# A change to a kernel

A Trainium2 kernel in Tile. Each change is traced through the code before it is run; then its result is given, and at the end why.

## The inputs

From the reference program:

~~~python
kernel_name = 'mk_macaron_d1_jaxref_r8_0ca6c4'
~~~

The reference program's inputs, by name, type and shape:

~~~text
L0_attn_x: float32 [8, 512, 128]
L0_attn_Wq: float32 [128, 128]
L0_attn_bq: float32 [128]
L0_attn_Wk: float32 [128, 128]
L0_attn_bk: float32 [128]
L0_attn_Wv: float32 [128, 128]
L0_attn_bv: float32 [128]
L0_attn_gamma: float32 [128]
L0_attn_beta: float32 [128]
L0_ffn_ln_gamma: float32 [128]
L0_ffn_ln_beta: float32 [128]
L0_ffn_router_w: float32 [8, 128]
L0_ffn_gate_up_w: float32 [8, 768, 128]
L0_ffn_down_w: float32 [8, 128, 384]
L0_ffn_shared_gate_up_w: float32 [256, 128]
L0_ffn_shared_down_w: float32 [128, 128]
~~~

## The kernel

This version passes the check below.

~~~python
from contextlib import ExitStack
import concourse.bass as bass
import concourse.tile as tile
from concourse import mybir
from concourse.masks import make_identity
from concourse._compat import with_exitstack
F32 = mybir.dt.float32
F16 = mybir.dt.float16
U32 = mybir.dt.uint32
I32 = mybir.dt.int32
AF = mybir.ActivationFunctionType
ALU = mybir.AluOpType
AX = mybir.AxisListType
P = 128
H = 128
NB = 8
W = 4
NE = 8
NF = 3
FF = NF * P
EW = 3 * FF
TOPK = 32
EPS = 1e-5
NEG_SLOPE = 0.01
TINY = 2.0**-126
TAKEN = -3.0e38
NG = 2
GB = NB // NG
GW = GB * W
GT = GW * P
NT = 2 * GT // P + NE - 1
NTP = (NT + 3) // 4 * 4
CH = 4
LAG = 0
EACH = 3
LEAD = 0
@with_exitstack
def kernel_body(
    ctx: ExitStack,
    tc: tile.TileContext,
    x: bass.AP,
    wqkvT: bass.AP,
    bqk: bass.AP,
    bv: bass.AP,
    attn_gamma: bass.AP,
    attn_beta: bass.AP,
    ffn_gb: bass.AP,
    router_wT: bass.AP,
    expert_w: bass.AP,
    sh_gate_upT: bass.AP,
    sh_downT: bass.AP,
    out: bass.AP,
):
    nc = tc.nc
    x_t = x.rearrange("b (w p) h -> b p w h", p=P)
    out_t = out.rearrange("b (w p) h -> b p w h", p=P)
    const = ctx.enter_context(tc.tile_pool(name="const", bufs=1))
    wts = ctx.enter_context(tc.tile_pool(name="wts", bufs=1))
    xpool = ctx.enter_context(tc.tile_pool(name="xpool", bufs=NB))
    grp = ctx.enter_context(tc.tile_pool(name="grp", bufs=2))
    one = ctx.enter_context(tc.tile_pool(name="one", bufs=1))
    front = ctx.enter_context(tc.tile_pool(name="front", bufs=GB))
    attn = ctx.enter_context(tc.tile_pool(name="attn", bufs=GB))
    work = ctx.enter_context(tc.tile_pool(name="work", bufs=2))
    small = ctx.enter_context(tc.tile_pool(name="small", bufs=2 * GB))
    hid = ctx.enter_context(tc.tile_pool(name="hid", bufs=3))
    gat = ctx.enter_context(tc.tile_pool(name="gat", bufs=4))
    ps_gu = ctx.enter_context(tc.tile_pool(name="ps_gu", bufs=3, space=bass.MemoryType.PSUM))
    ps_t = ctx.enter_context(tc.tile_pool(name="ps_t", bufs=1, space=bass.MemoryType.PSUM))
    ps_y = ctx.enter_context(tc.tile_pool(name="ps_y", bufs=1, space=bass.MemoryType.PSUM))
    ps_m = ctx.enter_context(tc.tile_pool(name="ps_m", bufs=3, space=bass.MemoryType.PSUM))
    dram = ctx.enter_context(tc.tile_pool(name="dram", bufs=1, space=bass.MemoryType.DRAM))
    xs = [xpool.tile([P, W, H], F32, tag="x", name=f"x_{b}") for b in range(NB)]
    for b in range(GB):
        nc.sync.dma_start(xs[b], x_t[b])
    gb = const.tile([P, 2], F32, tag="gb", name="gb")
    nc.sync.dma_start(gb, ffn_gb)
    rwT = const.tile([P, NE], F32, tag="rwT", name="rwT")
    nc.sync.dma_start(rwT, router_wT)
    gus = wts.tile([P, 2, P], F32, tag="gus", name="gu_sh")
    nc.sync.dma_start(gus, sh_gate_upT.rearrange("h (c f) -> h c f", f=P))
    dns = wts.tile([P, H], F32, tag="dns", name="dn_sh")
    nc.sync.dma_start(dns, sh_downT)
    for b in range(GB, NB):
        nc.sync.dma_start(xs[b], x_t[b])
    ew = wts.tile([P, NE * EW], F32, tag="ew", name="ew")
    for e in range(NE):
        nc.sync.dma_start(ew[:, e * EW : (e + 1) * EW], expert_w[e])
    wqkv = const.tile([P, 3, H], F32, tag="wqkv", name="wqkv")
    nc.sync.dma_start(wqkv, wqkvT.rearrange("t h o -> h t o"))
    bqk_sb = const.tile([P, 2], F32, tag="bqk", name="bqk_sb")
    nc.sync.dma_start(bqk_sb, bqk)
    bv_sb = const.tile([P, 1, H], F32, tag="bv", name="bv_sb")
    nc.sync.dma_start(bv_sb[:, 0, :], bv.to_broadcast([P, H]))
    ga_sb = const.tile([P, 1, H], F32, tag="ga", name="ga_sb")
    nc.sync.dma_start(ga_sb[:, 0, :], attn_gamma.to_broadcast([P, H]))
    be_sb = const.tile([P, 1, H], F32, tag="be", name="be_sb")
    nc.sync.dma_start(be_sb[:, 0, :], attn_beta.to_broadcast([P, H]))
    ident = const.tile([P, P], F32, tag="ident", name="ident")
    make_identity(nc, ident)
    mhalf = const.tile([P, GW], F32, tag="mhalf", name="mhalf")
    nc.gpsimd.memset(mhalf, -0.5)
    ones = const.tile([P, P], F32, tag="ones", name="ones")
    nc.gpsimd.memset(ones, 1.0)
    before = const.tile([P, P], F32, tag="before", name="before")
    nc.gpsimd.memset(before, 1.0)
    nc.gpsimd.affine_select(
        before, before, [[1, P]], ALU.is_gt, 0.0, base=0, channel_multiplier=-1
    )
    tri = const.tile([P, NE, NE], F32, tag="tri", name="tri")
    nc.gpsimd.memset(tri, 1.0)
    nc.gpsimd.affine_select(
        tri, tri, [[1, NE], [-1, NE]], ALU.is_ge, 0.0, base=0, channel_multiplier=0
    )
    zero = const.tile([1, H], F32, tag="zero", name="zero")
    nc.gpsimd.memset(zero, 0.0)
    def iota(name, shape, pattern, base=0, channel_multiplier=0, dtype=F32):
        t = const.tile(shape, dtype, tag=name, name=name)
        nc.gpsimd.iota(
            t, pattern, base=base, channel_multiplier=channel_multiplier,
            allow_small_or_imprecise_dtypes=True,
        )
        return t
    rev8 = iota("rev8", [P, 1, NE], [[0, 1], [-1, NE]], base=NE)
    lane = iota("lane", [P, 1, P], [[0, 1], [1, P]])
    tno = iota("tno", [P, 1, NTP], [[0, 1], [1, NTP]])
    fills = iota("fills", [P, 1, GW], [[0, 1], [P, GW]])
    toks = const.tile([P, 2, GW, 1], F16, tag="toks", name="toks")
    for k in range(2):
        sign = 1 - 2 * k
        nc.gpsimd.iota(
            toks[:, k], [[sign * P, GW], [0, 1]], base=sign, channel_multiplier=sign,
            allow_small_or_imprecise_dtypes=True,
        )
    PAD = GW // 2
    csum = []
    for i in range(2):
        t = const.tile([P, PAD + GW, NE], F32, tag=f"cs{i}", name=f"csum_{i}")
        nc.gpsimd.memset(t[:, 0:PAD, :], 0.0)
        csum.append(t)
    def stats(src, name):
        st = small.tile([P, W, 6], F32, tag="st", name=f"st{name}")
        mv = small.tile([P, W, 2], F32, tag="mv", name=f"mv{name}")
        for w in range(W):
            nc.vector.bn_stats(st[:, w, :], src[:, w, :])
        for w in range(W):
            nc.vector.bn_aggr(mv[:, w, :], st[:, w, :])
        return mv
    def scales(mv, name, factor=1.0, eps=EPS):
        ve = small.tile([P, W], F32, tag="ve", name=f"ve{name}")
        nc.gpsimd.tensor_scalar(ve, mv[:, :, 1], factor, eps, ALU.mult, ALU.add)
        rstd = small.tile([P, W], F32, tag="rstd", name=f"rstd{name}")
        nc.gpsimd.tensor_tensor(rstd, ve, mhalf[:, 0:W], ALU.pow)
        return rstd
    def shifts(mv, rstd, name):
        nb = small.tile([P, W], F32, tag="nb", name=f"nb{name}")
        nc.vector.scalar_tensor_tensor(nb, mv[:, :, 0], -1.0, rstd, ALU.mult, ALU.mult)
        return nb
    def normalize(dst, src, mv, rstd):
        for w in range(W):
            nc.vector.tensor_scalar(
                dst[:, w, :], src[:, w, :], mv[:, w, 0:1], rstd[:, w : w + 1],
                ALU.subtract, ALU.mult,
            )
    def normalize_act(dst, src, rstd, nb):
        for w in range(W):
            nc.scalar.activation(
                dst[:, w, :], src[:, w, :], AF.Identity,
                bias=nb[:, w : w + 1], scale=rstd[:, w : w + 1],
            )
    def transposed(src, name, n=W):
        tp = ps_m.tile([P, W, P], F32, tag="m", name=name)
        for w in range(n):
            nc.tensor.transpose(tp[:, w, :], src[:, w, :], ident)
        return tp
    routed = {}
    class Routing:
        pass
    def begin(key, g):
        r = routed[key, g] = Routing()
        r.rows = dram.tile([1 + GT, H], F32, tag=f"n{key}{g}", name=f"rows_{key}_{g}")
        r.ys = dram.tile([1 + 2 * GT, H], F32, tag=f"y{key}{g}", name=f"ys_{key}_{g}")
        nc.sync.dma_start(r.rows[0:1, :], zero)
        r.lgs = grp.tile([P, GW, NE], F32, tag="lgs", name=f"lgs_{key}_{g}")
        r.nT = {}
    def norm(key, b, on_act):
        g, i = divmod(b, GB)
        r = routed[key, g]
        xb = xs[b]
        nm = f"_{key}_{b}"
        mv = stats(xb, nm)
        yield
        rstd = scales(mv, nm, 1.0 + EPS, EPS * EPS)
        n = front.tile([P, W, H], F32, tag="n1", name=f"n1_{key}_{b}")
        if on_act:
            normalize_act(n, xb, rstd, shifts(mv, rstd, nm))
        else:
            normalize(n, xb, mv, rstd)
        rows_t = r.rows[1 : 1 + GT, :].rearrange("(b w p) h -> b p w h", p=P, w=W)
        nc.sync.dma_start(rows_t[i], n)
        yield
        tp = transposed(n, f"nTp_{key}_{b}")
        nT = r.nT[b] = front.tile([P, W, P], F32, tag="nT", name=f"nT_{key}_{b}")
        nc.scalar.activation(nT, tp, AF.Identity, bias=gb[:, 1:2], scale=gb[:, 0:1])
        yield
        lg = ps_m.tile([P, W, P], F32, tag="m", name=f"lg_{key}_{b}")
        for w in range(W):
            nc.tensor.matmul(lg[:, w, 0:NE], nT[:, w, :], rwT, start=True, stop=True)
        nc.vector.tensor_copy(r.lgs[:, i * W : (i + 1) * W, :], lg[:, :, 0:NE])
        yield
    def shared(key, b):
        g = b // GB
        xb, nT = xs[b], routed[key, g].nT[b]
        pg = ps_gu.tile([P, W, P], F32, tag="gu", name=f"pgs_{key}_{b}")
        nc.tensor.matmul(pg, gus[:, 0, :], nT, start=True, stop=True)
        pu = ps_gu.tile([P, W, P], F32, tag="gu", name=f"pus_{key}_{b}")
        nc.tensor.matmul(pu, gus[:, 1, :], nT, start=True, stop=True)
        s = work.tile([P, W, P], F32, tag="ss", name=f"ss_{key}_{b}")
        nc.scalar.activation(s, pg, AF.Silu)
        nc.vector.tensor_tensor(s, pu, s, ALU.mult)
        yield
        ysh = ps_m.tile([P, W, H], F32, tag="m", name=f"ysh_{key}_{b}")
        for w in range(W):
            nc.tensor.matmul(ysh[:, w, :], s[:, w, :], dns, start=True, stop=True)
        nc.vector.tensor_tensor(xb, ysh, xb, ALU.add)
        yield
    def route(key, g):
        r = routed[key, g]
        lgs = r.lgs
        full = [P, GW, NE]
        def big(tag):
            return one.tile(full, F32, tag=tag, name=f"{tag}_{key}_{g}")
        def col(tag):
            return one.tile([P, GW, 1], F32, tag=tag, name=f"{tag}_{key}_{g}")
        mx, sm, m0, m1, i0 = (col(t) for t in ("mx", "sm", "m0", "m1", "i0"))
        pr, eq, o0, o1 = (big(t) for t in ("pr", "eq", "o0", "o1"))
        nc.vector.tensor_reduce(mx[:, :, 0], lgs, AX.X, ALU.max)
        nc.vector.tensor_tensor(pr, lgs, mx.to_broadcast(full), ALU.subtract)
        nc.scalar.activation(pr, pr, AF.Exp)
        nc.vector.tensor_reduce(sm[:, :, 0], pr, AX.X, ALU.add)
        nc.vector.reciprocal(sm, sm)
        nc.vector.tensor_tensor(pr, pr, sm.to_broadcast(full), ALU.mult)
        nc.vector.scalar_tensor_tensor(pr, pr, TINY, pr, ALU.is_ge, ALU.mult)
        yield
        def first(o, m):
            nc.vector.tensor_reduce(m[:, :, 0], pr, AX.X, ALU.max)
            nc.vector.tensor_tensor(eq, pr, m.to_broadcast(full), ALU.is_equal)
            nc.vector.tensor_tensor(eq, eq, rev8.to_broadcast(full), ALU.mult)
            nc.vector.tensor_reduce(i0[:, :, 0], eq, AX.X, ALU.max)
            nc.vector.tensor_tensor(
                o, rev8.to_broadcast(full), i0.to_broadcast(full), ALU.is_equal
            )
        first(o0, m0)
        nc.vector.scalar_tensor_tensor(pr, o0, -4.0, pr, ALU.mult, ALU.add)
        yield
        first(o1, m1)
        yield
        a, c = csum
        own = big("own")
        nc.vector.tensor_tensor(own, o0, o1, ALU.add)
        nc.vector.tensor_copy(a[:, PAD:, :], own)
        step = 1
        while step < GW:
            nc.vector.tensor_tensor(
                c[:, PAD:, :], a[:, PAD:, :], a[:, PAD - step : PAD + GW - step, :], ALU.add
            )
            a, c = c, a
            step *= 2
        rank = ps_m.tile([P, W, P], F32, tag="m", name=f"rank_{key}_{g}")
        rank = rank.rearrange("p a b -> p (a b)")[:, 0 : (GW + 1) * NE]
        rank = rank.rearrange("p (w e) -> p w e", e=NE)
        nc.tensor.matmul(rank, ones, a[:, PAD - 1 :, :], start=True, stop=False)
        nc.tensor.matmul(rank[:, 0:GW, :], before, own, start=False, stop=True)
        yield
        cmp = one.tile([P, NE, GW], F32, tag="cmp", name=f"cmp_{key}_{g}")
        cnt = one.tile([P, NE, 1], F32, tag="cnt", name=f"cnt_{key}_{g}")
        nc.vector.tensor_copy(cnt[:, :, 0], rank[:, GW, :])
        nc.vector.tensor_tensor(
            cmp, cnt.to_broadcast([P, NE, GW]), fills.to_broadcast([P, NE, GW]), ALU.is_gt
        )
        tiles = one.tile([P, 1, NE], F32, tag="tiles", name=f"tiles_{key}_{g}")
        nc.vector.tensor_reduce(tiles[:, 0, :], cmp, AX.X, ALU.add)
        upto = one.tile([P, NE, NE], F32, tag="upto", name=f"upto_{key}_{g}")
        nc.vector.tensor_tensor(upto, tri, tiles.to_broadcast([P, NE, NE]), ALU.mult)
        end = one.tile([P, 1, NE], F32, tag="end", name=f"end_{key}_{g}")
        nc.vector.tensor_reduce(end[:, 0, :], upto, AX.X, ALU.add)
        base = one.tile([P, 1, NE], F32, tag="base", name=f"base_{key}_{g}")
        nc.vector.tensor_tensor(base, end, tiles, ALU.subtract)
        nc.vector.tensor_scalar(base, base, float(P), None, ALU.mult)
        yield
        at = big("at")
        nc.vector.tensor_tensor(at, rank[:, 0:GW, :], base.to_broadcast(full), ALU.add)
        posf = one.tile([P, 2, GW], F32, tag="posf", name=f"posf_{key}_{g}")
        for k, o in ((0, o0), (1, o1)):
            nc.vector.tensor_tensor(eq, o, at, ALU.mult)
            nc.vector.tensor_reduce(posf[:, k, :], eq, AX.X, ALU.add)
        pos = one.tile([P, 2 * GW, 1], U32, tag="pos", name=f"pos_{key}_{g}")
        nc.vector.tensor_copy(pos[:, :, 0], posf.rearrange("p k w -> p (k w)"))
        lo = one.tile([P, 2 * GW, 1], U32, tag="lo", name=f"lo_{key}_{g}")
        nc.vector.tensor_scalar(lo, pos, P - 1, None, ALU.bitwise_and)
        hi = one.tile([P, 2 * GW, 1], U32, tag="hi", name=f"hi_{key}_{g}")
        nc.vector.tensor_scalar(hi, pos, 7, None, ALU.logical_shift_right)
        yield
        hot = one.tile([P, 2 * GW, NTP], F16, tag="hot", name=f"hot_{key}_{g}")
        nc.vector.tensor_tensor(
            hot, tno.to_broadcast([P, 2 * GW, NTP]), hi.to_broadcast([P, 2 * GW, NTP]),
            ALU.is_equal,
        )
        for k in range(2):
            h = hot[:, k * GW : (k + 1) * GW, :]
            nc.vector.tensor_tensor(h, h, toks[:, k].to_broadcast([P, GW, NTP]), ALU.mult)
        yield
        inv = ps_m.tile([P, W, P], F32, tag="m", name=f"inv_{key}_{g}")
        inv = inv.rearrange("p a b -> p (a b)")[:, 0:NTP]
        part = 8
        for q in range(0, 2 * GW, part):
            lanes = work.tile([P, part, P], F16, tag="lanes", name=f"lanes_{key}_{g}_{q}")
            nc.vector.tensor_tensor(
                lanes, lane.to_broadcast([P, part, P]),
                lo[:, q : q + part, :].to_broadcast([P, part, P]), ALU.is_equal,
            )
            for j in range(part):
                i = q + j
                nc.tensor.matmul(
                    inv, lanes[:, j, :], hot[:, i, :], start=(i == 0), stop=(i == 2 * GW - 1)
                )
            yield
        r.src = grp.tile([P, NTP], U32, tag="src", name=f"src_{key}_{g}")
        signed = one.tile([P, NTP], F32, tag="signed", name=f"signed_{key}_{g}")
        nc.vector.tensor_copy(signed, inv)
        nc.vector.scalar_tensor_tensor(r.src, signed, -1.0, signed, ALU.mult, ALU.max)
        whose = one.tile([P, NTP, NE], F32, tag="whose", name=f"whose_{key}_{g}")
        nc.vector.tensor_tensor(
            whose, end.to_broadcast([P, NTP, NE]),
            tno.rearrange("p o t -> p t o").to_broadcast([P, NTP, NE]), ALU.is_le,
        )
        ex = one.tile([P, NTP], F32, tag="ex", name=f"ex_{key}_{g}")
        nc.vector.tensor_reduce(ex, whose, AX.X, ALU.add)
        r.off = grp.tile([P, NTP], I32, tag="off", name=f"off_{key}_{g}")
        nc.vector.tensor_scalar(r.off, ex, float(NE - 1), float(EW), ALU.min, ALU.mult)
        second = one.tile([P, NTP], F32, tag="second", name=f"second_{key}_{g}")
        nc.vector.tensor_scalar(second, signed, 0.0, float(GT), ALU.is_lt, ALU.mult)
        r.dst = grp.tile([P, NTP], U32, tag="dst", name=f"dst_{key}_{g}")
        nc.vector.tensor_tensor(r.dst, r.src, second, ALU.add)
        th = col("th")
        nc.vector.tensor_tensor(th, m0, m1, ALU.subtract)
        nc.scalar.activation(th, th, AF.Tanh, scale=0.5)
        r.gates = grp.tile([P, 2, GW], F32, tag="gates", name=f"gates_{key}_{g}")
        nc.vector.tensor_scalar(r.gates[:, 0, :], th[:, :, 0], 0.25, 0.25, ALU.mult, ALU.add)
        nc.vector.tensor_scalar(r.gates[:, 1, :], th[:, :, 0], -0.25, 0.25, ALU.mult, ALU.add)
        yield
    def experts(key, g):
        r = routed[key, g]
        r.written = []
        got, offs, hs, ys = {}, {}, {}, {}
        def fetch(c):
            n = min(CH, NT - c * CH)
            xg = gat.tile([P, CH, H], F32, tag="xg", name=f"xg_{key}_{g}_{c}")
            for j in range(n):
                t = c * CH + j
                nc.gpsimd.indirect_dma_start(
                    xg[:, j, :], None, r.rows,
                    bass.IndirectOffsetOnAxis(ap=r.src[:, t : t + 1], axis=0),
                )
            got[c] = xg, n
        def turn(c):
            xg, n = got[c]
            tp = transposed(xg, f"xTp_{key}_{g}_{c}", n)
            xT = gat.tile([P, CH, P], F32, tag="xT", name=f"xT_{key}_{g}_{c}")
            nc.scalar.activation(
                xT[:, 0:n, :], tp[:, 0:n, :], AF.Identity, bias=gb[:, 1:2], scale=gb[:, 0:1]
            )
            _, vals = nc.values_load_multi_w_load_instructions(
                r.off[0:1, c * CH : c * CH + CH], engines=[mybir.EngineType.PE],
                min_val=0, max_val=(NE - 1) * EW,
                skip_runtime_bounds_check_because="clamped to the last expert's offset",
            )
            for j in range(n):
                offs[c * CH + j] = vals[j]
            got[c] = xT, n
        def up(t):
            xT = got[t // CH][0][:, t % CH, :]
            o = offs[t]
            pg = ps_gu.tile([P, FF], F32, tag="gu", name=f"pg_{key}_{g}_{t}")
            nc.tensor.matmul(pg, xT, ew[:, bass.ds(o, FF)], start=True, stop=True)
            pu = ps_gu.tile([P, FF], F32, tag="gu", name=f"pu_{key}_{g}_{t}")
            nc.tensor.matmul(pu, xT, ew[:, bass.ds(o + FF, FF)], start=True, stop=True)
            s = hid.tile([P, NF, P], F32, tag="s", name=f"s_{key}_{g}_{t}")
            sf = s.rearrange("p f t -> p (f t)")
            nc.scalar.activation(sf, pg, AF.Silu)
            nc.vector.tensor_tensor(sf, pu, sf, ALU.mult)
            hs[t] = s
        def flip(t):
            s = hs[t]
            tp = ps_t.tile([P, NF, P], F32, tag="t", name=f"hTp_{key}_{g}_{t}")
            for f in range(NF):
                nc.tensor.transpose(tp[:, f, :], s[:, f, :], ident)
            hT = hid.tile([P, NF, P], F32, tag="hT", name=f"hT_{key}_{g}_{t}")
            nc.scalar.copy(hT, tp)
            hs[t] = hT
        def down(t):
            hT, o = hs.pop(t), offs[t]
            c, j = divmod(t, CH)
            if j == 0:
                ys[c] = ps_y.tile([P, CH, H], F32, tag="y", name=f"y_{key}_{g}_{c}")
            y = ys[c]
            for f in range(NF):
                nc.tensor.matmul(
                    y[:, j, :], hT[:, f, :], ew[:, bass.ds(o + 2 * FF + f * H, H)],
                    start=(f == 0), stop=(f == NF - 1),
                )
            if j == CH - 1 or t == NT - 1:
                yb = gat.tile([P, CH, H], F32, tag="yb", name=f"yb_{key}_{g}_{c}")
                nc.scalar.copy(yb[:, 0 : j + 1, :], y[:, 0 : j + 1, :])
                for i in range(j + 1):
                    u = c * CH + i
                    put = nc.gpsimd.indirect_dma_start(
                        r.ys, bass.IndirectOffsetOnAxis(ap=r.dst[:, u : u + 1], axis=0),
                        yb[:, i, :], None,
                    )
                    r.written.append(put)
        chunks = (NT + CH - 1) // CH
        ahead = 3
        for c in range(min(ahead, chunks)):
            fetch(c)
        for t in range(NT + 2):
            if t < NT:
                if t % CH == 0:
                    c = t // CH
                    turn(c)
                    if c + ahead < chunks:
                        fetch(c + ahead)
                up(t)
            if 0 <= t - 1 < NT:
                flip(t - 1)
            if 0 <= t - 2 < NT:
                down(t - 2)
            yield
    def combine(key, b):
        g, i = divmod(b, GB)
        r = routed[key, g]
        xb = xs[b]
        yg = gat.tile([P, 2, W, H], F32, tag="yg", name=f"yg_{key}_{b}")
        ys_t = r.ys[1 : 1 + 2 * GT, :].rearrange("(k b w p) h -> b k p w h", k=2, p=P, w=W)
        for k in range(2):
            nc.sync.dma_start(yg[:, k], ys_t[i, k])
        yield
        for w in range(W):
            for k in range(2):
                q = i * W + w
                nc.vector.scalar_tensor_tensor(
                    xb[:, w, :], yg[:, k, w, :], r.gates[:, k, q : q + 1], xb[:, w, :],
                    ALU.mult, ALU.add,
                )
        yield
    def attention(b):
        xb = xs[b]
        h = attn.tile([P, W, H], F32, tag="h", name=f"ha_{b}")
        mv = stats(xb, f"_a_{b}")
        yield
        rstd = scales(mv, f"_a_{b}")
        normalize_act(h, xb, rstd, shifts(mv, rstd, f"_a_{b}"))
        nc.gpsimd.tensor_tensor(xb, xb, be_sb.to_broadcast([P, W, H]), ALU.add)
        yield
        tp = transposed(h, f"hTp_{b}")
        hT = attn.tile([P, W, P], F32, tag="a0", name=f"haT_{b}")
        nc.scalar.copy(hT, tp)
        yield
        qkT = []
        for i, s in enumerate("qk"):
            pq = ps_m.tile([P, W, P], F32, tag="m", name=f"p{s}_{b}")
            nc.tensor.matmul(pq, wqkv[:, i, :], hT, start=True, stop=True)
            t = attn.tile([P, W, P], F32, tag=f"a{i + 1}", name=f"{s}T_{b}")
            nc.scalar.activation(t, pq, AF.Identity, bias=bqk_sb[:, i : i + 1])
            qkT.append(t)
        yield
        psc = ps_m.tile([P, W, P], F32, tag="m", name=f"psc_{b}")
        for w in range(W):
            nc.tensor.matmul(psc[:, w, :], qkT[0][:, w, :], qkT[1][:, w, :], start=True, stop=True)
        sc = attn.tile([P, W, P], F32, tag="sc", name=f"sc_{b}")
        nc.scalar.activation(sc, psc, AF.Copy, scale=float(H) ** -0.5)
        yield
        pv = ps_m.tile([P, W, H], F32, tag="m", name=f"pv_{b}")
        for w in range(W):
            nc.tensor.matmul(pv[:, w, :], hT[:, w, :], wqkv[:, 2, :], start=True, stop=True)
        v = attn.tile([P, W, H], F32, tag="v", name=f"v_{b}")
        nc.vector.tensor_tensor(v, pv, bv_sb.to_broadcast([P, W, H]), ALU.add)
        yield
        tk = attn.tile([P, W, P], F32, tag="a0", name=f"tk_{b}")
        src = sc
        for r in range(TOPK // 8):
            m8 = small.tile([P, W, 8], F32, tag="am8", name=f"am8_{b}_{r}")
            for w in range(W):
                nc.vector.max(m8[:, w, :], src[:, w, :])
            if r == 0:
                nm = small.tile([P, W], F32, tag="nm", name=f"nm_{b}")
                nc.vector.tensor_scalar(nm, m8[:, :, 0], -1.0, None, ALU.mult)
            yield
            for w in range(W):
                nc.vector.match_replace(tk[:, w, :], m8[:, w, :], src[:, w, :], TAKEN)
            if r == 0:
                for w in range(W):
                    nc.scalar.activation(
                        sc[:, w, :], sc[:, w, :], AF.Exp, bias=nm[:, w : w + 1]
                    )
            src = tk
            yield
        nc.vector.scalar_tensor_tensor(sc, tk, TAKEN, sc, ALU.is_equal, ALU.mult)
        rs = small.tile([P, W, 1], F32, tag="rs", name=f"rs_{b}")
        nc.vector.tensor_reduce(rs[:, :, 0], sc, AX.X, ALU.add)
        nc.vector.reciprocal(rs, rs)
        yield
        tp = transposed(sc, f"pTp_{b}")
        pT = attn.tile([P, W, P], F32, tag="a1", name=f"pT_{b}")
        nc.scalar.copy(pT, tp)
        yield
        po = ps_m.tile([P, W, H], F32, tag="m", name=f"po_{b}")
        for w in range(W):
            nc.tensor.matmul(po[:, w, :], pT[:, w, :], v[:, w, :], start=True, stop=True)
        o = attn.tile([P, W, H], F32, tag="a2", name=f"o_{b}")
        for w in range(W):
            nc.scalar.activation(
                o[:, w, :], po[:, w, :], AF.Copy, scale=rs[:, w, :]
            )
        nc.vector.scalar_tensor_tensor(o, o, NEG_SLOPE, o, ALU.mult, ALU.max)
        nc.gpsimd.tensor_tensor(o, o, h, ALU.add)
        yield
        mv = stats(o, f"_o_{b}")
        yield
        rstd = scales(mv, f"_o_{b}")
        normalize_act(o, o, rstd, shifts(mv, rstd, f"_o_{b}"))
        nc.gpsimd.tensor_tensor(o, o, ga_sb.to_broadcast([P, W, H]), ALU.mult)
        nc.vector.tensor_tensor(xb, xb, o, ALU.add)
        yield
    def chain(*gens):
        for g in gens:
            yield from g
    def together(gens, lag=0):
        gens, n = list(gens), 0
        live = dict(enumerate(gens))
        while live:
            for i in list(live):
                if n >= i * lag:
                    try:
                        next(live[i])
                    except StopIteration:
                        del live[i]
                        continue
                    yield
            n += 1
    def side(main, beside, each, lead=0):
        for _ in range(lead):
            next(beside, None)
        for _ in main:
            for _ in range(each):
                next(beside, None)
        for _ in beside:
            pass
    def blocks(g):
        return range(g * GB, (g + 1) * GB)
    def run(gen):
        for _ in gen:
            pass
    def per_block(b):
        return chain(combine(0, b), attention(b), norm(1, b, True), shared(1, b))
    def between(g):
        begin(1, g)
        return chain(together((per_block(b) for b in blocks(g)), LAG), route(1, g))
    def finish(g):
        for b in blocks(g):
            yield from combine(1, b)
            nc.sync.dma_start(out_t[b], xs[b])
    for g in range(NG):
        begin(0, g)
    run(together(norm(0, b, False) for b in blocks(0)))
    run(route(0, 0))
    nc.gpsimd.tensor_scalar(dns, dns, 0.5, None, ALU.mult)
    run(together(shared(0, b) for b in blocks(0)))
    run(together((chain(norm(0, b, False), shared(0, b)) for b in blocks(1)), 1))
    side(experts(0, 0), route(0, 1), 1)
    side(experts(0, 1), between(0), EACH, LEAD)
    side(experts(1, 0), between(1), EACH, LEAD)
    side(experts(1, 1), finish(0), 1)
    run(finish(1))
def kernel(**inputs):
    import numpy as np
    import concourse.bacc as bacc
    from concourse.bass_utils import run_bass_kernel_spmd
    a = {k: np.asarray(v) for k, v in inputs.items()}
    down = a["L0_ffn_down_w"].transpose(0, 2, 1).reshape(NE, NF, P, H).transpose(0, 2, 1, 3)
    arrays = {
        "x": a["L0_attn_x"],
        "wqkvT": np.stack([a["L0_attn_Wq"].T, a["L0_attn_Wk"].T, a["L0_attn_Wv"].T]),
        "bqk": np.stack([a["L0_attn_bq"], a["L0_attn_bk"]], axis=1),
        "bv": a["L0_attn_bv"][None],
        "attn_gamma": a["L0_attn_gamma"][None],
        "attn_beta": a["L0_attn_beta"][None],
        "ffn_gb": np.stack([a["L0_ffn_ln_gamma"], a["L0_ffn_ln_beta"]], axis=1),
        "router_wT": a["L0_ffn_router_w"].T,
        "expert_w": np.concatenate(
            [a["L0_ffn_gate_up_w"].transpose(0, 2, 1), down.reshape(NE, P, NF * H)], axis=2
        ),
        "sh_gate_upT": a["L0_ffn_shared_gate_up_w"].T,
        "sh_downT": a["L0_ffn_shared_down_w"].T,
    }
    arrays = {f"in_{k}": np.ascontiguousarray(v) for k, v in arrays.items()}
    nc = bacc.Bacc("TRN2", target_bir_lowering=False, num_devices=1)
    args = [
        nc.dram_tensor(k, v.shape, mybir.dt.from_np(v.dtype), kind="ExternalInput").ap()
        for k, v in arrays.items()
    ]
    out = nc.dram_tensor("out_x", a["L0_attn_x"].shape, F32, kind="ExternalOutput").ap()
    with tile.TileContext(nc) as tc:
        kernel_body(tc, *args, out)
    r = run_bass_kernel_spmd(nc, [arrays], core_ids=[0])
    return r.results[0]["out_x"]
~~~

## The check

Each version is built for the chip and then run in the instruction-level simulator with its race detector on. The run must end, and the outputs must be finite and agree with the reference within bounds. A version can fail by a data race, a semaphore race, a deadlock, NaN or inf, wrong values, a read of memory that it has not written, or a refusal by the build. The simulator fills memory that was never written with NaN and refuses most reads of bytes that still belong to an earlier tile. Tile gives a tile its slot at its first write; tiles of one tag take their slots in the order in which the code first writes them, while other ready work may be reordered; a deadlock over slots is found when the kernel is built. The race detector takes semaphore waits and drains, with what follows from them, as order. Queue order serves between TensorE's matmuls and transposes, except in the row-tile case below; on another engine it does not order a compute instruction's write after an earlier compute instruction's read, whatever the distance. It also counts as data races, when nothing orders them, two engines on one PSUM bank and 32-partition quadrant, reads included; two matmuls from different row tiles of one tiling mode into one bank and quadrant; and two Pool instructions in which different Q7 cores both read or both write the same 16 partitions, the cores being counted from each operand's start partition. A wait on an engine's compute instruction covers its earlier compute instructions. Most reads of SBUF or PSUM bytes last written under another tensor's name are refused, padding included.

## Change 1, to the kernel above

~~~diff
--- before.py
+++ after.py
@@ -132,6 +132,7 @@
             toks[:, k], [[sign * P, GW], [0, 1]], base=sign, channel_multiplier=sign,
             allow_small_or_imprecise_dtypes=True,
         )
+    spare = iota("spare", [P, NTP], [[P, NTP]], base=1 + 2 * GT, channel_multiplier=1)
     PAD = GW // 2
     csum = []
     for i in range(2):
@@ -179,7 +180,7 @@
     def begin(key, g):
         r = routed[key, g] = Routing()
         r.rows = dram.tile([1 + GT, H], F32, tag=f"n{key}{g}", name=f"rows_{key}_{g}")
-        r.ys = dram.tile([1 + 2 * GT, H], F32, tag=f"y{key}{g}", name=f"ys_{key}_{g}")
+        r.ys = dram.tile([1 + 2 * GT + NTP * P, H], F32, tag=f"y{key}{g}", name=f"ys_{key}_{g}")
         nc.sync.dma_start(r.rows[0:1, :], zero)
         r.lgs = grp.tile([P, GW, NE], F32, tag="lgs", name=f"lgs_{key}_{g}")
         r.nT = {}
@@ -341,7 +342,10 @@
         second = one.tile([P, NTP], F32, tag="second", name=f"second_{key}_{g}")
         nc.vector.tensor_scalar(second, signed, 0.0, float(GT), ALU.is_lt, ALU.mult)
         r.dst = grp.tile([P, NTP], U32, tag="dst", name=f"dst_{key}_{g}")
-        nc.vector.tensor_tensor(r.dst, r.src, second, ALU.add)
+        nc.vector.tensor_tensor(second, second, r.src, ALU.add)
+        nobody = one.tile([P, NTP], F32, tag="nobody", name=f"nobody_{key}_{g}")
+        nc.vector.scalar_tensor_tensor(nobody, signed, 0.0, spare, ALU.is_equal, ALU.mult)
+        nc.vector.tensor_tensor(r.dst, second, nobody, ALU.add)
         th = col("th")
         nc.vector.tensor_tensor(th, m0, m1, ALU.subtract)
         nc.scalar.activation(th, th, AF.Tanh, scale=0.5)
@@ -351,7 +355,7 @@
         yield
     def experts(key, g):
         r = routed[key, g]
-        r.written = []
+        r.written, r.group = [], f"ys_{key}_{g}"
         got, offs, hs, ys = {}, {}, {}, {}
         def fetch(c):
             n = min(CH, NT - c * CH)
@@ -418,6 +422,9 @@
                         r.ys, bass.IndirectOffsetOnAxis(ap=r.dst[:, u : u + 1], axis=0),
                         yb[:, i, :], None,
                     )
+                    put = put.ins
+                    tc.declare_no_dep(put, group=r.group, reason="rows of other tokens")
+                    tc.add_to_no_dep_group(r.group, put)
                     r.written.append(put)
         chunks = (NT + CH - 1) // CH
         ahead = 3
~~~

### Trace

**Step 1. The hunks.**
- Hunk 1 adds `spare`, a `[P, NTP]` F32 tile in `const`, written by a GpSimd `iota`.
- Hunk 2 grows the DRAM tile `r.ys` by `NTP * P` rows.
- Hunk 3 rebuilds `r.dst` in three VectorE instructions, with `second` updated in place and a new tile `nobody` in pool `one`.
- Hunk 4 names a group `ys_{key}_{g}` for each call of `experts`.
- Hunk 5 applies `tc.declare_no_dep` and `tc.add_to_no_dep_group` to every scatter into `r.ys`.

**Step 2. Constants.** GB = 4, GW = 16, GT = 2048, NT = 32 + 7 = 39, NTP = 40. `r.ys` has 1 + 4096 + 5120 = 9217 rows, indices 0 to 9216. The four `ys` tiles take about 4.5 MiB of DRAM each. `spare` and `nobody` add 160 bytes per partition each, so no SBUF sum is formed. No PSUM tile changes.

**Step 3. Values of `spare`.** The pattern `[[P, NTP]]` with `base=1 + 2 * GT` and `channel_multiplier=1` gives spare[p, t] = 4097 + 128t + p.
- (0, 0) gives 4097.
- (5, 20) gives 6662.
- (127, 38), the last column scattered, gives 9088.
- (127, 39) gives 9216, the last row.

All values are distinct, lie in bounds and are exact in fp32. They start one row above the last row that `combine` reads. The iota writes the whole tile under its own name before `route` reads it, and Tile tracks that GpSimd to VectorE dependency. Its GpSimd neighbours, the `toks` iotas and the `csum` memsets, touch other tiles.

**Step 4. Values of `r.dst`.** `toks[p, 0, w]` = 128w + p + 1 and `toks[p, 1, w]` is its negative. The range is ±1 to ±2048, exact in F16. `signed` is the token number of a filled position and 0 for an empty one, since the `inv` group begins with `start=(i == 0)` over all 40 columns.
- signed = +7: src 7, second 0 + 7, nobody 0, dst 7.
- signed = −7: src 7, second 2048 + 7, nobody 0, dst 2055.
- signed = −2048: dst 4096.
- signed = 0 at (5, 20): src 0, second 0, nobody 6662, dst 6662.

Are two destinations ever equal? Each token has one first and one second choice, and rank plus `base` gives each choice a position of its own. Filled positions therefore cover rows 1 to 4096 once each, and empty ones take unique spare rows. Row 0 is no longer written, and `ys_t = r.ys[1 : 1 + 2 * GT, :]` never reads it. The Trainium skill's page "DMA: Bandwidth & Descriptors" requires unique indices within one scatter, and this layout meets that.

**Step 5. Legality of the new VectorE operands.** `tensor_tensor(second, second, r.src, ALU.add)` reads F32 and U32 from SBUF and writes exactly over its first input. Integer operands are converted to fp32, and the values stay below 2^24. `scalar_tensor_tensor(nobody, signed, 0.0, spare, ...)` has two SBUF inputs, both starting at partition 0, so no quadrant mismatch arises. The final add writes whole numbers up to 9216 into U32.

`nobody` has one slot. It is written in full and read by the next instruction within the same `route`, so it is free before the next `route` call, and no slot cycle forms. The edges `second` → `r.dst` and `nobody` → `r.dst` are tracked tile dependencies.

**Step 6. Write against write in `r.ys`.** Each `experts` call issues 39 scatters: chunks 0 to 8 with four each, and chunk 9 (t = 36 to 38) with three. The group is meant to drop the edges among them. By step 4 the rows actually written are disjoint, so unordered scatters do not overlap in bytes.

One doubt remains. Every scatter names the whole of `r.ys` as its destination operand. The printed check does not say whether the detector counts the indexed rows or the whole operand.

**Step 7. Which other waits go with the declaration?** The lines are `tc.declare_no_dep(put, group=r.group, ...)` followed by `tc.add_to_no_dep_group(r.group, put)`. Only scatters join the group.
- The read of `yb[:, i, :]` depends on `nc.scalar.copy(yb..., y...)`, which is not a member.
- The read of `r.dst` depends on a VectorE write, also not a member.
- `yb` has four slots. Chunk 4 takes chunk 0's slot on a release that depends on all accessors of that tile, and these are the copy into it and its four scatters.

None of these edges has a group member at both ends, so they stay.

**Step 8. The readers in `combine`.** `nc.sync.dma_start(yg[:, k], ys_t[i, k])` reads 512 rows. For i = 0 these are rows 1 to 512 (k = 0) and 2049 to 2560 (k = 1). For i = 3, k = 1, they are rows 3585 to 4096. Any of the 39 scatters may have written some of those rows.

Before the change the scatters formed a write-after-write chain on `r.ys`. A wait on the last one then covered all 39 through the waits along the chain. After the change no write-after-write edge links them.

The same DMA page states that descriptors on one engine and queue may finish their writes out of order and that nothing orders DMAs across the 16 engines. A wait on scatter 38 alone therefore says nothing about scatter 37.

Does the code add the missing edges? `r.written` collects every `put`, but no printed line reads the list, and `combine` adds no manual dependency.

**Step 9. What remains ordered by other routes.** The copy into `yb` for chunk c ≥ 4 follows the completion of chunk c − 4. Chunk 9's copy thus follows chunk 5 and chunk 1, and scatter 38 follows that copy.

Chunks 6, 7 and 8 (scatters 24 to 35) and scatters 36 and 37 get no such order from `yb`. The first read, `combine(0, 0)` in `between(0)`, is traced directly after `experts(0, 0)` ends.

The read is safe if Tile's access history keeps all 39 full-tile writers for a later reader, rather than the latest one. That code is not among the printed lines, and the Trainium skill does not say.

**Step 10. Weighing.** The index arithmetic, bounds, dtypes, space and slots all close (steps 2 to 5). The printed lines contain nothing that is wrong on every schedule. Two exposures are possible, and both would be reported as data races.

The first in time is scatter against scatter (step 6). The line `r.dst = second + nobody` closes it wherever real rows are compared.

The riskiest access is the load of `ys_t[i, k]`. The declaration is limited by `group=r.group` to pairs of scatters, and the load is no member, so its read-after-write edges are not among those the printed lines remove. That argument is what closes the access.

The unused `r.written` list and the unseen history rule leave a real chance that only the last writer is awaited. The forecast is a pass by a narrow margin, with a data race on `r.ys` as the failure to expect otherwise.

Verdict before the run: it passes the check (chance of passing: 55 in 100).

### Result

The version passed the check. It also gave the right result on a Trainium2 chip.

## Why change 1 passed

A near version failed with a data race:

~~~text
RaceCondition: Single-core race (core 0)
WRITE(ys_0_0_178) without proper synchronization with prior op WRITE(ys_0_0_178) that updates DMASW2_49 to 144, but this WRITE only waited on DMASW2_49 >= 128. Both are SDMA packets (numbered per (queue, engine) ring, over the whole run, in the order their producers registered them): prior is packets on SWDGE queue 0 (qPoolDynamic) engines 0,1,2,3,4,5,6,7,8,9,10,11,12,13,14,15 (#66 on engine 0); current is packets on SWDGE queue 0 (qPoolDynamic) engines 11,12,13,14,15 (#73 on engine 0): the two DMAs spray these bytes over their engines differently (or the simulator does not know which engine m [cut]
[cut]
~~~

From that version to this one:

~~~diff
--- before.py
+++ after.py
@@ -133,4 +133,5 @@
             allow_small_or_imprecise_dtypes=True,
         )
+    spare = iota("spare", [P, NTP], [[P, NTP]], base=1 + 2 * GT, channel_multiplier=1)
     PAD = GW // 2
     csum = []
@@ -180,5 +181,5 @@
         r = routed[key, g] = Routing()
         r.rows = dram.tile([1 + GT, H], F32, tag=f"n{key}{g}", name=f"rows_{key}_{g}")
-        r.ys = dram.tile([1 + 2 * GT, H], F32, tag=f"y{key}{g}", name=f"ys_{key}_{g}")
+        r.ys = dram.tile([1 + 2 * GT + NTP * P, H], F32, tag=f"y{key}{g}", name=f"ys_{key}_{g}")
         nc.sync.dma_start(r.rows[0:1, :], zero)
         r.lgs = grp.tile([P, GW, NE], F32, tag="lgs", name=f"lgs_{key}_{g}")
@@ -342,5 +343,8 @@
         nc.vector.tensor_scalar(second, signed, 0.0, float(GT), ALU.is_lt, ALU.mult)
         r.dst = grp.tile([P, NTP], U32, tag="dst", name=f"dst_{key}_{g}")
-        nc.vector.tensor_tensor(r.dst, r.src, second, ALU.add)
+        nc.vector.tensor_tensor(second, second, r.src, ALU.add)
+        nobody = one.tile([P, NTP], F32, tag="nobody", name=f"nobody_{key}_{g}")
+        nc.vector.scalar_tensor_tensor(nobody, signed, 0.0, spare, ALU.is_equal, ALU.mult)
+        nc.vector.tensor_tensor(r.dst, second, nobody, ALU.add)
         th = col("th")
         nc.vector.tensor_tensor(th, m0, m1, ALU.subtract)
~~~

The weak place is the set of scatters into `r.ys`. `tc.declare_no_dep(put, group=r.group, ...)` drops the write-after-write order among the 39 scatters of one `experts` call. The near version has that declaration but keeps `tensor_tensor(r.dst, r.src, second, ALU.add)`, which gives dst 0 wherever `signed` is 0. Each call scatters 39 × 128 = 4992 positions and fills 4096, so 896 empty ones aim at row 0. The message names two writes of `ys_0_0_178`: the later waited for `DMASW2_49 >= 128`, the prior raises it to 144. It names no row; row 0 is likely, being the only shared one.

The deciding rule is the check's: two unordered writes to the same bytes race. The Trainium skill's page "DMA: Bandwidth & Descriptors" agrees that one queue does not order DMAs. In the original kernel Tile's write-after-write waits protected that line.

Here `scalar_tensor_tensor(nobody, signed, 0.0, spare, ALU.is_equal, ALU.mult)` and `tensor_tensor(r.dst, second, nobody, ALU.add)` send an empty position to row 4097 + 128t + p, unique and at most 9216 in the 9217-row tile. Filled positions take rows 1 to 4096 once each, the only rows `combine` reads. Both versions declare the same group, so the disjoint rows are what separates them. The chip run also gave the right result.

The trace in hindsight. Step 4 decided it: every destination is unique, which step 6 tied to the unordered scatters. Steps 8 and 9 each hold a false sentence. Step 8 says that a wait on scatter 38 alone says nothing about scatter 37. On the page it cites, all 16 engines post an increment for a DMA issued from GpSimd, and each increment lands only after every earlier write from its engine, so such a wait does bear on earlier scatters. Step 9 says that `combine(0, 0)` is traced directly after `experts(0, 0)` ends. `begin(1, 0)` and the first step of `experts(0, 1)`, with its gathers, are traced in between.

The result settles step 6's doubt: the detector goes by the rows written, since the whole-tile operand stands in both versions and only the one with shared rows raced. It also settles steps 8 and 9 for this build: the loads of `ys_t[i, k]` raised no race, so they are ordered after the scatters; how Tile keeps the writers is not printed. Steps 7, 9 and 10 rested on the unprinted meaning of the group calls. Step 10 ranked the load as riskiest, while the near version broke at scatter against scatter.

To carry over. When a change removes the ordering among indirect scatters into one tensor, compute the destination index of every position, empty and padding ones included, and check that no row is named twice and that the largest fits the tensor. A common dump row that was harmless under write-after-write waits becomes a race once those waits go.
